# A change to a kernel

A Trainium2 kernel in raw Bass. Each change is traced through the code before it is run; then its result is given, and at the end why.

## The inputs

From the reference program:

~~~python
kernel_name = 'mk_recurrent_d2_jaxref_r8_7e23df'
~~~

The reference program's inputs, by name, type and shape:

~~~text
L0_attn_x: float32 [2, 1024, 128]
L0_ffn_signatures_raw: float32 [64, 128]
L0_ffn_knot_values: float32 [8]
L0_ffn_temperature: float32 [1]
L0_ffn_compress_w1: float32 [128, 32]
L0_ffn_compress_b1: float32 [32]
L0_ffn_compress_w2: float32 [32, 2]
L0_ffn_compress_b2: float32 [2]
L0_ffn_spline_w1: float32 [64, 2, 16]
L0_ffn_spline_b1: float32 [64, 16]
L0_ffn_spline_w2: float32 [64, 16, 1]
L0_ffn_spline_b2: float32 [64, 1]
L0_ffn_directions: float32 [64, 128]
L0_ffn_norm_gamma: float32 [128]
L0_ffn_norm_beta: float32 [128]
L0_ffn_output_scale: float32 [1]
L1_attn_W_q: float32 [128, 128]
L1_attn_W_k: float32 [128, 128]
L1_attn_W_v: float32 [128, 128]
L1_attn_W_o: float32 [128, 128]
L1_attn_gn_weight: float32 [128]
L1_attn_gn_bias: float32 [128]
L1_ffn_gate_w: float32 [128, 8]
L1_ffn_gate_b: float32 [8]
L1_ffn_w1: float32 [8, 128, 512]
L1_ffn_b1: float32 [8, 512]
L1_ffn_w2: float32 [8, 512, 128]
L1_ffn_b2: float32 [8, 128]
~~~

## The kernel

This version passes the check below. Parts that the changes do not touch are left out, as marked.

~~~python
from contextlib import ExitStack
import concourse.bass as bass
from concourse import mybir
F32 = mybir.dt.float32
BF16 = mybir.dt.bfloat16
U32 = mybir.dt.uint32
ALU = mybir.AluOpType
ACT = mybir.ActivationFunctionType
AX = mybir.AxisListType
P = 128
D = 128
NB, SEQ = 2, 1024
N = NB * SEQ
NT = N // P
TB = SEQ // P
QT = 4
NQ = NT // QT
QW = QT * P
EPS = 1e-5
NTILES, TPC = 64, 8
NCL = NTILES // TPC
NKNOT = 8
COMP, GRID = 32, 16
NSC = NTILES + NCL
TW1, TB1, TW2, TB2, TDIR = 0, 2 * GRID, 3 * GRID, 4 * GRID, 4 * GRID + 1
TABW = TDIR + D
H, DH = 16, 8
C = 32
CT, CQ, CB = P // C, QW // C, SEQ // C
NG, GH = 4, 4
NE, CAP, F = 8, 80, 512
FT = F // P
SLOTS = NE * CAP
NOWHERE = 2 * N
CONST_COLS = {}
def _layout():
    at = 0
# ... lines 38 to 44 stand in the diff
CONST_W = _layout()
def kernel_program(nc, L0_attn_x, L0_ffn_signatures_raw, L0_ffn_knot_values, L0_ffn_temperature,
                   L0_ffn_compress_w1, L0_ffn_compress_b1, L0_ffn_compress_w2, L0_ffn_compress_b2,
                   L0_ffn_spline_w1, L0_ffn_spline_b1, L0_ffn_spline_w2, L0_ffn_spline_b2,
                   L0_ffn_directions, L0_ffn_norm_gamma, L0_ffn_norm_beta, L0_ffn_output_scale,
# ... lines 50 to 54 left out
    with ExitStack() as ctx:
        def sb(name, shape, dt=F32):
            return ctx.enter_context(nc.sbuf_tensor(name, shape, dt))
        def sem(name):
            return ctx.enter_context(nc.semaphore(name))
        bank = [ctx.enter_context(nc.psum_tensor(f"bank{i}", [P, 512], F32)) for i in range(8)]
        bank_filled = [sem(f"bank{i}_filled") for i in range(8)]
        bank_emptied = [sem(f"bank{i}_emptied") for i in range(8)]
        cst = sb("cst", [P, CONST_W])
        def K(name, parts=P):
            at, w = CONST_COLS[name]
            return cst[0:parts, at:at + w]
        x = sb("x", [P, NT, D])
        xn = sb("xn", [P, NT, D + 1])
        prob = sb("prob", [P, NT, D])
        xnT = sb("xnT", [P, N])
        pT = sb("pT", [P, N])
        ebuf = sb("ebuf", [P, 2, TB, QW])
        stats = sb("stats", [P, NT, 6])
        mv = sb("mv", [P, NT, 2])
        veps = sb("veps", [P, NT])
        rstd = sb("rstd", [P, NT])
        sumexp = sb("sumexp", [P, NT])
        rsum = sb("rsum", [P, NT])
        lse = sb("lse", [P, NT])
        nlse = sb("nlse", [P, NT])
        negent = sb("negent", [P, NT])
        nexp = sb("nexp", [P, NT])
        s0 = sb("s0", [P, NT, D + 1])
        ratio = sb("ratio", [P, NT])
# ... lines 85 to 90 left out
        temp = sb("temp", [P, 2])
        cw1 = sb("cw1", [P, COMP])
        cb1 = sb("cb1", [COMP, 1])
        cw2 = sb("cw2", [COMP, 2])
        cb2 = sb("cb2", [P, 2])
        hT_room = sb("hT_room", [P, N])
        hT = hT_room[0:COMP, :]
        comp = sb("comp", [P, NT, 2])
        table = sb("table", [NTILES, TABW])
        gamma = sb("gamma", [P, D])
        beta = sb("beta", [P, D])
        oscale = sb("oscale", [P, 1])
# ... lines 103 to 108 left out
        sel8 = sb("sel8", [P, NT, 8])
# ... lines 110 to 113 left out
        small = sb("small", [P, 6, NT * 8])
# ... lines 115 to 117 left out
        xn2 = sb("xn2", [P, NT, D])
        wT = sb("wT", [P, 4, P])
        wraw = xn2[:, 0:4, :]
# ... lines 121 to 128 left out
        gpt = sb("gpt", [P, 3, NT])
        idx_f = sb("idx_f", [CAP, NE, 6])
        idx_t = sb("idx_t", [CAP, 3, NE])
# ... lines 132 to 137 stand in the diff
        xn2T = xnT
        w1 = sb("w1", [P, NE, F])
        w2 = sb("w2", [P, NE, FT, D])
        kexp = pT[:, :].rearrange("p (c a) -> p c a", c=CQ)
        qexp = ebuf[:, 0].rearrange("p a b -> p (a b)")[:, NG * QW:2 * NG * QW].rearrange("p (c a) -> p c a", c=CQ)
        vexp = [hT_room[:, :].rearrange("p (c a) -> p c a", c=CQ),
                xn[:, :, :].rearrange("p a b -> p (a b)")[:, 0:N].rearrange("p (c a) -> p c a", c=CQ)]
        smask = ebuf[:, 0].rearrange("p a b -> p (a b)")[:, 0:NG * QW].rearrange("p (c g i) -> p c g i", c=CQ, g=NG)
# ... lines 146 to 151 left out
        def q_keep(q):
            return cal_a[:, :, :, :].rearrange("p a b c -> p (a b c)")[:, QW * (q % 2):QW * (q % 2) + QW]
        kd = y[:, 0:TB, :]
        vtok = sc[:, :, :].rearrange("p a b -> p (a b)")[:, 0:TB * D].rearrange("p (t d) -> p t d", t=TB)
        kvm = prob[:, 0:TB, :].rearrange("p a b -> p (a b)").rearrange("p (e c) -> p e c", e=C)
        state = prob[:, TB:NT, :].rearrange("p a b -> p (a b)").rearrange("p (e c) -> p e c", e=C)
        dtab = s0[:, :, :].rearrange("p a b -> p (a b)")[:, 0:C * CB]
        yT = oneT_room
        slot_mask = picked_room[:, :].bitcast(BF16).rearrange("p (t s) -> p t s", t=NT)
        g_tok = picked_room[:, 0:NT * D].rearrange("p (t d) -> p t d", t=NT)
        ident_in = sem("ident_in")
# ... lines 163 to 168 stand in the diff
        dve_step = sem("dve_step")
        pool_step = sem("pool_step")
        var_ready = sem("var_ready")
        rstd_ready = sem("rstd_ready")
        xn_ready = sem("xn_ready")
        exp_ready = sem("exp_ready")
        lse_ready = sem("lse_ready")
        nlse_ready = sem("nlse_ready")
        p_ready = sem("p_ready")
        negent_ready = sem("negent_ready")
# ... lines 179 to 184 left out
        cal_in = sem("cal_in")
        cal_exp = sem("cal_exp")
# ... lines 187 to 189 left out
        silu_ready = sem("silu_ready")
        x2_ready = sem("x2_ready")
        xn2_ready = sem("xn2_ready")
        rows_stored = sem("rows_stored")
# ... lines 194 to 209 left out
        g_in = [sem(f"g_in{q}") for q in range(NQ)]
# ... lines 211 to 215 left out
        quarters = range(NQ)
        turns = {
            0: ["sigT", "xnT0", "xnT2", "oneT0", "oneT2", "xn2T0", "xn2T2", "b1T", "QT0", "vrep0.1", "vrep0.3", "QT1", "vrep1.1", "vrep1.3",
# ... lines 219 to 228 stand in the diff
        last = {2: ["s2_2"], 3: ["s2_3"], 4: ["gn1"], 5: ["gd1"]}
        for i in range(NG):
# ... lines 231 to 237 stand in the diff
        def psum(name):
            return bank[turn[name][0]]
        def free(pe, name):
            b, n = turn[name]
            assert in_order[b].pop(0) == name, name
            if n:
                pe.wait_ge(bank_emptied[b], n)
            return bank[b]
        def filled(eng, name):
            b, n = turn[name]
            eng.wait_ge(bank_filled[b], n + 1)
            return bank[b]
        def moved(eng, name):
            b, n = turn[name]
            eng.wait_ge(bank_emptied[b], n + 1)
        block = ctx.enter_context(nc.Block())
        def bc(ap, shape):
            return ap.to_broadcast(shape)
        @block.sync
        def _(sp):
            i0, iw = CONST_COLS["ident"]
            xr = L0_attn_x.rearrange("b (t p) d -> p (b t) d", p=P)
            for q in range(NQ):
                sp.dma_start(x[:, QT * q:QT * q + QT, :], xr[:, QT * q:QT * q + QT, :]).then_inc(x_in[q], 16)
# ... lines 262 to 267 stand in the diff
            sp.dma_start(gnw[:, 1:2], L1_attn_gn_bias.unsqueeze(1)).then_inc(w_in, 16)
            sp.dma_start(gate_w[:, :], L1_ffn_gate_w).then_inc(w_in, 16)
            sp.dma_start(gate_b[:, :], L1_ffn_gate_b.partition_broadcast(P)).then_inc(w_in, 16)
            sp.dma_start(b1raw[:, :], L1_ffn_b1.rearrange("e (f p) -> (e f) p", p=P)).then_inc(w_in, 16)
            sp.dma_start(b2r[:, :, :], L1_ffn_b2.partition_broadcast(CAP)).then_inc(moe_in, 16)
            sp.dma_start(w1[:, :, :], L1_ffn_w1.rearrange("e d f -> d e f")).then_inc(moe_in, 16)
            sp.dma_start(w2[:, :, :, :], L1_ffn_w2.rearrange("e (f p) d -> p e f d", p=P)).then_inc(moe_in, 16)
# ... lines 275 to 283 stand in the diff
            for q in range(NQ):
                sp.dma_start(g_tok[:, QT * q:QT * q + QT, :], growv[:, QT * q:QT * q + QT, :]).then_inc(g_in[q], 16)
            outr = out_rows.rearrange("(t p) d -> p t d", p=P)
# ... lines 287 to 293 stand in the diff
        def _(pool):
            n_step = [0]
            def link(ins):
                n_step[0] += 1
                ins.then_inc(pool_step, 1)
                pool.wait_ge(pool_step, n_step[0])
            uses = [0]
            def inv_sqrt(out_ap, var_ap, n, parts=P):
# ... lines 302 to 312 stand in the diff
            for b in range(NB):
                ts = slice(TB * b, TB * b + TB)
                inv_sqrt(rstd[:, ts], mv[:, ts, 1], TB)
                pool.wait_ge(yhat_ready, b + 1)
# ... lines 317 to 332 stand in the diff
            inv_sqrt(gns[:, 0, 6:7], gns[:, 0, 5:6], 1)
            pool.wait_ge(silu2_ready, 1)
            pool.wait_ge(zeros_stored, 16)
# ... lines 336 to 338 left out
            inv_sqrt(gns[:, 1, 6:7], gns[:, 1, 5:6], 1)
        @block.scalar
        def _(act):
# ... lines 342 to 358 stand in the diff
                act.wait_ge(xn_ready, q + 2)
                act.activation(prob[:, ts, :], xn[:, ts, 0:D], ACT.Exp).then_inc(exp_ready, 1)
                filled(act, f"xnT{q}")
                act.activation(xnT[:, QW * q:QW * q + QW], psum(f"xnT{q}")[:, :], ACT.Copy).then_inc(bank_emptied[turn[f"xnT{q}"][0]], 1)
            for q in range(NQ):
                filled(act, f"sc{q}")
                act.activation(sc[:, QT * q:QT * q + QT, :], psum(f"sc{q}")[:, :].rearrange("p (a b) -> p a b", a=QT)[:, :, 0:NSC],
                               ACT.Copy).then_inc(bank_emptied[turn[f"sc{q}"][0]], 1)
            act.wait_ge(temp_ready, 1)
            moved(act, "sc3")
            act.activation(small[:, 0, :].rearrange("p (a b) -> p a b", b=8), sc[:, :, NTILES:NSC], ACT.Exp,
                           scale=temp[:, 1:2]).then_inc(cal_exp, 1)
            act.wait_ge(p_ready, NQ)
            act.activation(lse[:, :], sumexp[:, :], ACT.Ln).then_inc(lse_ready, 1)
# ... lines 373 to 381 stand in the diff
                    filled(act, f"A{QT * (half - 1) - 1}")
                for j in range(TB):
                    filled(act, f"S{b}.{h}.{j}")
                    act.activation(ebuf[:, half % 2, j, :], psum(f"S{b}.{h}.{j}")[:, :], ACT.Exp,
                                   bias=nlse[:, TB * b + j:TB * b + j + 1]).then_inc(bank_emptied[2 + j % 2], 1)
            def attention_copy(h):
                for i in range(QT):
                    t = QT * h + i
                    filled(act, f"A{t}")
                    act.activation(s0[:, t, :], psum(f"A{t}")[:, 0:D + 1], ACT.Copy).then_inc(bank_emptied[4 + t % 2], 1)
            def ffn_silu(b):
                act.wait_ge(yaff_ready, b + 1)
# ... lines 394 to 411 stand in the diff
            for i in range(8):
# ... lines 413 to 425 stand in the diff
                act.activation(xn2T[:, QW * q:QW * q + QW], psum(f"xn2T{q}")[:, :], ACT.Copy).then_inc(bank_emptied[turn[f"xn2T{q}"][0]], 1)
            def output_copy(q):
                filled(act, f"y{q}")
                act.activation(yT[:, QW * q:QW * q + QW], psum(f"y{q}")[:, :], ACT.Copy).then_inc(bank_emptied[7], 1)
            def value_copies(b):
                for k in range(2):
                    q = 2 * b + k
                    filled(act, f"vtok{q}")
                    act.activation(vtok[:, QT * k:QT * k + QT, :], psum(f"vtok{q}")[:, :].rearrange("p (a b) -> p a b", a=QT),
                                   ACT.Copy).then_inc(bank_emptied[turn[f"vtok{q}"][0]], 1)
            def spread(q):
                filled(act, f"KT{q}")
                if q:
                    filled(act, f"R{q - 1}.{NG - 1}")
                for m in range(GH):
                    ins = act.activation(kexp[:, :, C * m:C * m + C], psum(f"KT{q}")[:, :].rearrange("p (c j) -> p c j", c=CQ),
                                         ACT.Copy, scale=K("mask_k")[:, m:m + 1])
                ins.then_inc(bank_emptied[1], 1)
# ... lines 444 to 458 left out
            act.activation(b1T[:, :], psum("b1T")[:, 0:NE * FT], ACT.Copy).then_inc(bank_emptied[0], 1)
            act.wait_ge(lg_ready, 1)
            act.activation(small[:, 1, :], small[:, 0, :], ACT.Exp).then_inc(lgexp_ready, 1)
# ... lines 462 to 478 left out
        def _(pe):
            idt = K("ident")
            pe.wait_ge(ident_in, 16)
            def done(ins, name):
                ins.then_inc(bank_filled[turn[name][0]], 1)
# ... lines 484 to 497 left out
            for q in range(NQ):
                pe.wait_ge(xn_ready, q + 2)
                transposes(f"xnT{q}", [xn[:, QT * q + i, 0:D] for i in range(QT)])
                if q == 1:
                    pe.wait_ge(sigT_ready, 1)
# ... lines 503 to 509 stand in the diff
                ob = free(pe, f"h0_{q}")
                done(pe.matmul(ob[0:COMP, :], cw1[:, :], xnT[:, QW * q:QW * q + QW], start=True, stop=True), f"h0_{q}")
            def components():
                ob = free(pe, "comp")
                for t in range(NT):
                    if t % QT == 0:
                        moved(pe, f"h0_{t // QT}")
                    ins = pe.matmul(ob[:, 2 * t:2 * t + 2], hT[:, P * t:P * t + P], cw2[:, :], start=True, stop=True)
                done(ins, "comp")
            def scores(b, h):
                for j in range(TB):
                    name = f"S{b}.{h}.{j}"
                    ob = free(pe, name)
                    t = TB * b + j
                    done(pe.matmul(ob[:, :], xnT[:, P * t:P * t + P], pT[:, SEQ * b + QW * h:SEQ * b + QW * h + QW],
                                   start=True, stop=True), name)
            def values(b, h):
                half = 2 * b + h
                for i in range(QT):
                    t = QT * half + i
                    ob = free(pe, f"A{t}")
                    for j in range(TB):
                        if i == 0:
                            moved(pe, f"S{b}.{h}.{j}")
                        ins = pe.matmul(ob[:, 0:D + 1], ebuf[:, half % 2, j, P * i:P * i + P], xn[:, TB * b + j, :],
                                        start=(j == 0), stop=(j == TB - 1))
                    done(ins, f"A{t}")
            def pick_rows():
                pe.wait_ge(onehot_ready, 1)
                for q in range(NQ):
                    transposes(f"oneT{q}", [onehot[:, QT * q + i, :] for i in range(QT)])
                for i in range(NT // 2):
                    name = f"pick{i}"
                    ob = free(pe, name)
                    moved(pe, f"oneT{2 * i // QT}")
                    for k in range(2):
# ... lines 546 to 571 stand in the diff
                for t in range(TB * b, TB * b + TB):
                    if t % QT == 0:
                        moved(pe, f"xn2T{t // QT}")
                    ins = pe.matmul(ob[:, NE * t:NE * t + NE], xn2T[:, P * t:P * t + P], gate_w[:, :], start=True, stop=True)
                if b == NB - 1:
# ... lines 577 to 588 left out
            def chunk_products(b):
                for k in range(2):
                    moved(pe, f"ktok{2 * b + k}")
                    moved(pe, f"vtok{2 * b + k}")
                for c in range(CT):
                    ob = free(pe, f"KV{b}.{c}")
                    rows = slice(C * c, C * c + C)
                    for t in range(TB):
                        for g in range(NG):
                            cols = slice(C * g, C * g + C)
                            ins = pe.matmul(ob[cols, C * t:C * t + C], kd[rows, t, cols], vtok[rows, t, cols],
                                            start=True, stop=True, tile_position=(C * c, C * g))
                    done(ins, f"KV{b}.{c}")
# ... lines 602 to 676 left out
            def expert_out(e):
                name = f"eo{e // 2}"
                ob = free(pe, name) if e % 2 == 0 else psum(name)
# ... lines 680 to 689 left out
                    t = QT * q + i
                    ins = pe.matmul(ob[:, P * i:P * i + P], yT[:, P * t:P * t + P], wT[:, 3, :], start=True, stop=True)
                done(ins, f"s2_{q}")
# ... lines 693 to 701 stand in the diff
            chunk_scores(0)
            chunk_inputs(1)
            chunk_outputs(0)
# ... lines 705 to 707 left out
            chunk_products(1)
# ... lines 709 to 734 left out
        def _(dve):
            n_step = [0]
            def link(ins):
                n_step[0] += 1
                ins.then_inc(dve_step, 1)
                dve.wait_ge(dve_step, n_step[0])
# ... lines 741 to 745 left out
            def tile_stats(src, ts):
                for t in ts:
                    ins = dve.bn_stats(stats[:, t, :], src[:, t, 0:D])
                link(ins)
                for t in ts:
                    ins = dve.bn_aggr(mv[:, t, :], stats[:, t, :])
                return variances(ins)
            def normalize(q):
                dve.wait_ge(rstd_ready, q + 1)
# ... lines 755 to 773 left out
            dve.tensor_copy(sigT[:, 0:NTILES], psum("sigT")[:, 0:NTILES]).then_inc(bank_emptied[0], 1)
# ... lines 775 to 777 left out
            dve.scalar_tensor_tensor(out=sigT[:, NTILES:NSC], in0=clsum[:, 0:NCL], scalar=0.0, in1=clsum[:, NCL:2 * NCL],
                                     op0=ALU.is_gt, op1=ALU.subtract).then_inc(sigT_ready, 1)
# ... lines 780 to 783 left out
            link(dve.tensor_scalar(temp[:, 0:1], temp[:, 0:1], 1e-6, None, ALU.add))
            link(dve.reciprocal(temp[:, 1:2], temp[:, 0:1]))
            dve.tensor_scalar(temp[:, 1:2], temp[:, 1:2], -1.0, None, ALU.mult).then_inc(temp_ready, 1)
            link(dve.tensor_tensor(dknots[:, 0:7], knots[:, 1:8], knots[:, 0:7], ALU.subtract))
            for q in quarters:
                ts = slice(QT * q, QT * q + QT)
                dve.wait_ge(exp_ready, q + 1)
                link(dve.tensor_reduce(sumexp[:, ts], prob[:, ts, :], AX.X, ALU.add))
                link(dve.reciprocal(rsum[:, ts], sumexp[:, ts]))
                dve.tensor_tensor(prob[:, ts, :], prob[:, ts, :], bc(rsum[:, ts].unsqueeze(2), [P, QT, D]), ALU.mult).then_inc(p_ready, 1)
            W = NT * 8
            rows = lambda i: small[:, i, :]
            r3 = lambda i: small[:, i, :].rearrange("p (a b) -> p a b", b=8)
            def calibrate(n):
                dve.wait_ge(cal_exp, n + 1)
                link(dve.tensor_scalar(rows(1), rows(0), 1.0, None, ALU.add))
                link(dve.reciprocal(rows(1), rows(1)))
                link(dve.tensor_scalar(rows(1), rows(1), float(NKNOT - 1), None, ALU.mult))
                ge = cal_a[:, :, :, :].rearrange("p t a b -> p (t a) b")
                hot = cal_b[:, :, :, :].rearrange("p t a b -> p (t a) b")
                part = cal_a[:, :, :, :].rearrange("p t a b -> p (t a) b")[:, :, 0:7]
                link(dve.tensor_tensor(ge, bc(rows(1).unsqueeze(2), [P, W, 8]), bc(K("thr").unsqueeze(1), [P, W, 8]), ALU.is_ge))
                link(dve.tensor_tensor(hot, ge[:, :, 0:7], ge[:, :, 1:8], ALU.subtract))
                link(dve.tensor_reduce(rows(2), ge[:, :, 1:7], AX.X, ALU.add))
                link(dve.tensor_tensor(rows(1), rows(1), rows(2), ALU.subtract))
                link(dve.tensor_tensor(part, hot, bc(dknots[:, 0:7].unsqueeze(1), [P, W, 7]), ALU.mult))
                link(dve.tensor_reduce(rows(2), part, AX.X, ALU.add))
                link(dve.tensor_tensor(part, hot, bc(knots[:, 0:7].unsqueeze(1), [P, W, 7]), ALU.mult))
                link(dve.tensor_reduce(rows(3), part, AX.X, ALU.add))
                link(dve.tensor_tensor(rows(1), rows(1), rows(2), ALU.mult))
                link(dve.tensor_tensor(gate8[:, :, :].rearrange("p a b -> p (a b)"), rows(1), rows(3), ALU.add))
            def first_max(out8, values):
# ... lines 816 to 819 left out
                return dve.tensor_tensor(out8, r3(4), bc(row16[:, 0, :].unsqueeze(2), [P, NT, 8]), ALU.is_equal)
            calibrate(0)
            link(first_max(ohc[:, :, :], gate8[:, :, :]))
            link(dve.tensor_tensor(cal_a[:, :, :, :], sc[:, :, 0:NTILES].rearrange("p t (c l) -> p t c l", c=NCL),
                                   bc(ohc[:, :, :].unsqueeze(3), [P, NT, NCL, TPC]), ALU.mult))
            dve.tensor_reduce(sel8[:, :, :], cal_a[:, :, :, :].rearrange("p t c l -> p t l c"), AX.X, ALU.add).then_inc(cal_in, 1)
            calibrate(1)
            link(first_max(ohl[:, :, :], gate8[:, :, :]))
            dve.tensor_tensor(onehot[:, :, :].rearrange("p t (c l) -> p t c l", c=NCL),
                              bc(ohc[:, :, :].unsqueeze(3), [P, NT, NCL, TPC]),
                              bc(ohl[:, :, :].unsqueeze(2), [P, NT, NCL, TPC]), ALU.mult).then_inc(onehot_ready, 1)
            filled(dve, "comp")
            dve.tensor_tensor(comp[:, :, :], psum("comp")[:, 0:2 * NT].rearrange("p (a b) -> p a b", b=2),
                              bc(cb2[:, :].unsqueeze(1), [P, NT, 2]), ALU.add).then_inc(bank_emptied[6], 1)
# ... lines 834 to 845 stand in the diff
            col = lambda at: picked[:, :, at:at + GRID]
            dve.tensor_tensor(spl[:, 0], col(TW1), bc(comp[:, :, 0:1], [P, NT, GRID]), ALU.mult)
            link(dve.tensor_tensor(spl[:, 1], col(TW1 + GRID), bc(comp[:, :, 1:2], [P, NT, GRID]), ALU.mult))
            link(dve.tensor_tensor(spl[:, 0], spl[:, 0], spl[:, 1], ALU.add))
            link(dve.tensor_tensor(spl[:, 0], spl[:, 0], col(TB1), ALU.add))
            link(dve.scalar_tensor_tensor(out=spl[:, 1], in0=spl[:, 0], scalar=0.0, in1=col(TW2), op0=ALU.max, op1=ALU.mult))
# ... lines 852 to 858 stand in the diff
                    ins = dve.scalar_tensor_tensor(out=y[:, t, :], in0=picked[:, t, TDIR:TABW], scalar=row16[:, 1, t:t + 1],
                                                   in1=xn[:, t, 0:D], op0=ALU.mult, op1=ALU.add)
                link(ins)
                n = tile_stats(y, tr)
                dve.wait_ge(rstd_ready, n)
# ... lines 864 to 893 stand in the diff
            dve.tensor_tensor(r3(2), psum("lg")[:, 0:W].rearrange("p (a b) -> p a b", b=NE),
                              bc(gate_b[:, :].unsqueeze(1), [P, NT, NE]), ALU.add).then_inc(bank_emptied[6], 1)
            moved(dve, "lg")
            link(dve.tensor_reduce(row16[:, 2, :], r3(2), AX.X, ALU.max))
            dve.tensor_tensor(r3(0), r3(2), bc(row16[:, 2, :].unsqueeze(2), [P, NT, NE]), ALU.subtract).then_inc(lg_ready, 1)
            dve.wait_ge(lg_ready, 1)
            first_max(ohc[:, :, :], r3(0)).then_inc(exp_mask_ready, 1)
            def chunk_products(b):
                for c in range(CT):
                    filled(dve, f"KV{b}.{c}")
                    dve.tensor_tensor(kvm.rearrange("p e (t c) -> p e t c", c=CT)[:, :, :, c],
                                      psum(f"KV{b}.{c}")[:, 0:C * TB].rearrange("p (t e) -> p e t", e=C),
                                      bc(K("mask_kv").unsqueeze(2), [P, C, TB]), ALU.mult).then_inc(bank_emptied[2 + c], 1)
            def chunk_states(b):
                for c in range(CT):
# ... lines 909 to 911 left out
                dve.tensor_tensor_scan(flat(state), dtab, flat(kvm), 0.0, ALU.mult, ALU.add).then_inc(state_ready, 1)
            def chunk_operands(q):
# ... lines 914 to 916 left out
                dve.tensor_tensor(q_keep(q).rearrange("p (c i) -> p c i", c=CQ), psum(f"QT{q}")[:, :].rearrange("p (c i) -> p c i", c=CQ),
                                  bc(K("decay_q").unsqueeze(1), [P, CQ, C]), ALU.mult).then_inc(bank_emptied[0], 1)
                moved(dve, f"QT{q}")
                for i in range(QT):
                    name = f"vrep{q}.{i}"
                    filled(dve, name)
                    dve.tensor_tensor(vexp[q % 2][:, CT * i:CT * i + CT, :], psum(name)[:, :].rearrange("p (c a) -> p c a", c=CT),
                                      bc(K("mask_v").unsqueeze(1), [P, CT, P]), ALU.mult).then_inc(bank_emptied[turn[name][0]], 1)
            def chunk_decays(q):
                if q:
                    filled(dve, f"y{q - 1}")
                for k in range(QT):
                    name = f"R{q}.{k}"
                    filled(dve, name)
                    dve.tensor_tensor(smask[:, CT * k:CT * k + CT, :, :].rearrange("p c g i -> p c (g i)"),
                                      psum(name)[:, :].rearrange("p (c a) -> p c a", c=CT),
                                      bc(K("decay_s").unsqueeze(1), [P, CT, P]), ALU.mult).then_inc(bank_emptied[2 + k], 1)
            def dispatch_positions():
                filled(dve, "tot")
                dve.tensor_copy(rows(3).rearrange("p (e t) -> p e t", e=NE),
                                psum("tot")[:, 0:W].rearrange("p (t e) -> p e t", e=NE)).then_inc(bank_emptied[7], 1)
                moved(dve, "tot")
                link(dve.tensor_tensor_scan(rows(4), K("reset"), rows(3), 0.0, ALU.mult, ALU.add))
                link(dve.tensor_tensor(rows(5), rows(4), rows(3), ALU.subtract))
                filled(dve, "cum")
                dve.tensor_tensor(r3(2), psum("cum")[:, 0:W].rearrange("p (t e) -> p t e", e=NE),
                                  rows(5).rearrange("p (e t) -> p t e", e=NE), ALU.add).then_inc(bank_emptied[6], 1)
# ... lines 944 to 951 left out
            def slot_masks():
                for t in range(NT):
                    dve.tensor_scalar(slot_mask[:, t, :], K("iota"), slotv[:, t:t + 1], None, ALU.is_equal).then_inc(slotmask_ready, 1)
# ... lines 955 to 957 left out
                dve.tensor_copy(info[:, :, 0:2], K("ids").rearrange("p (t k) -> p t k", k=2))
# ... lines 959 to 964 left out
            def slot_indices():
                filled(dve, "idx")
                dve.tensor_copy(idx_f[:, :, :], psum("idx")[0:CAP, 0:8 * NE].rearrange("p (e k) -> p e k", e=NE)[:, :, 0:6])\
                    .then_inc(bank_emptied[6], 1)
# ... lines 969 to 974 left out
                link(dve.tensor_tensor(idx_t[:, 2, :], idx_t[:, 1, :], K("oob", CAP), ALU.mult))
# ... lines 976 to 982 left out
            def norm_middle(b):
                gv = lambda a, w=1: gns[:, b, a:a + w]
                filled(dve, f"gn{b}")
                dve.tensor_copy(gv(2, 2), psum(f"gn{b}")[:, 0:2]).then_inc(bank_emptied[turn[f"gn{b}"][0]], 1)
                moved(dve, f"gn{b}")
                link(dve.tensor_tensor(gv(8), gv(0), gv(2), ALU.subtract))
                dve.tensor_tensor(gv(4), gv(8), gv(8), ALU.mult).then_inc(gn_dev, 1)
            def norm_end(b):
                gv = lambda a, w=1: gns[:, b, a:a + w]
                filled(dve, f"gd{b}")
                dve.tensor_tensor(gv(5), psum(f"gd{b}")[:, 0:1], gv(3), ALU.add).then_inc(bank_emptied[turn[f"gd{b}"][0]], 1)
                moved(dve, f"gd{b}")
                n = variances(dve.tensor_copy(gv(9), gv(5)))
                dve.wait_ge(rstd_ready, n)
# ... lines 997 to 1000 left out
            def gather_copies():
                for h in range(2):
                    filled(dve, f"xgT{h}")
                    dve.tensor_copy(xgT[:, 4 * h:4 * h + 4, :], psum(f"xgT{h}")[:, 0:4 * CAP].rearrange("p (e c) -> p e c", e=4))\
                        .then_inc(bank_emptied[turn[f"xgT{h}"][0]], 1)
            def hidden_sum(e):
                name = f"h{e}"
                filled(dve, name)
                dve.tensor_tensor(hb[:, e % 4], psum(name)[:, 0:FT * CAP].rearrange("p (f c) -> p f c", f=FT),
                                  bc(b1T[:, FT * e:FT * e + FT].unsqueeze(2), [P, FT, CAP]), ALU.add)\
                    .then_inc(bank_emptied[turn[name][0]], 1)
            def expert_sum(h):
                es = slice(2 * h, 2 * h + 2)
                filled(dve, f"eo{h}")
                dve.tensor_tensor(eo[:, es, :], psum(f"eo{h}")[0:CAP, 0:2 * D].rearrange("p (e d) -> p e d", e=2), b2r[:, es, :], ALU.add)\
                    .then_inc(bank_emptied[0], 1)
# ... lines 1017 to 1022 left out
            def finish(q):
                ts = slice(QT * q, QT * q + QT)
                filled(dve, f"s2_{q}")
                dve.wait_ge(g_in[q], 16)
                dve.tensor_tensor(g_tok[:, ts, :], psum(f"s2_{q}")[:, :].rearrange("p (a b) -> p a b", a=QT), g_tok[:, ts, :], ALU.mult)\
                    .then_inc(bank_emptied[turn[f"s2_{q}"][0]], 1)
                moved(dve, f"s2_{q}")
                dve.tensor_tensor(x[:, ts, :], x[:, ts, :], g_tok[:, ts, :], ALU.add).then_inc(fin_ready, 1)
# ... lines 1031 to 1065 left out
def constants():
    import numpy as np
    p = np.arange(P)
    gamma = 1.0 - 2.0 ** (-5.0 - np.arange(H))
# ... lines 1070 to 1075 left out
    for g in range(NG):
        c["decay_s"][:, C * g:C * g + C] = np.where(i[None, :] >= j[:, None], gamma[GH * g + m][:, None] ** -j[:, None], 0)
# ... lines 1078 to 1081 left out
    c["decay_k"][:] = gamma[p // DH][None, :] ** (C - j)[:, None]
    c["decay_q"][:] = gamma[p // DH][:, None] ** i[None, :] / np.sqrt(DH)
    c["gamma_c"][:] = gamma[p // DH][:, None] ** C
    c["thr"][:] = [-1] + list(range(1, NKNOT - 1)) + [1e30]
    c["rev"][:] = np.arange(NE, 0, -1)
    c["slot0"][:] = CAP * np.arange(NE) - 1
# ... lines 1088 to 1094 stand in the diff
        c["repeat"][:, P * k:P * k + P] = p[:, None] == C * k + (p % C)[None, :]
    return np.concatenate([c[k] for k in CONST_COLS], axis=1).astype(np.float32)
_INS = ['L0_attn_x', 'L0_ffn_signatures_raw', 'L0_ffn_knot_values', 'L0_ffn_temperature', 'L0_ffn_compress_w1',
        'L0_ffn_compress_b1', 'L0_ffn_compress_w2', 'L0_ffn_compress_b2', 'L0_ffn_spline_w1', 'L0_ffn_spline_b1',
        'L0_ffn_spline_w2', 'L0_ffn_spline_b2', 'L0_ffn_directions', 'L0_ffn_norm_gamma', 'L0_ffn_norm_beta',
        'L0_ffn_output_scale', 'L1_attn_W_q', 'L1_attn_W_k', 'L1_attn_W_v', 'L1_attn_W_o', 'L1_attn_gn_weight',
# ... lines 1101 to 1119 left out
~~~

## The check

Each version is built for the chip and then run in the instruction-level simulator with its race detector on. The run must end, and the outputs must be finite and agree with the reference within bounds. A version can fail by a data race, a semaphore race, a deadlock, NaN or inf, wrong values, a read of memory that it has not written, or a refusal by the build. The simulator fills memory that was never written with NaN and refuses most reads of bytes that still belong to an earlier tile.

## Change 1, to the kernel above

~~~diff
--- before.py
+++ after.py
@@ -38,7 +38,7 @@
     for name, width in (("ident", P), ("tri", P), ("ones", P), ("avg8", P), ("decay_s", NG * C),
                         ("mask_v", P), ("mask_kv", C), ("mask_k", GH), ("mask_q", NG), ("decay_k", P), ("decay_q", C),
                         ("gamma_c", 1), ("thr", NKNOT), ("rev", NE), ("slot0", NE), ("iota", SLOTS),
-                        ("ids", NT * 2), ("neghalf", NT), ("oob", NE), ("reset", NE * NT), ("repeat", CT * P)):
+                        ("ids", NT * 2), ("oob", NE), ("reset", NE * NT), ("repeat", CT * P)):
         CONST_COLS[name] = (at, width)
         at += width
     return at
@@ -132,6 +132,7 @@
         idx_load = sb("idx_load", [CAP, NE], U32)
         idx_store = sb("idx_store", [CAP, NE], U32)
         gprob = sb("gprob", [CAP, NE])
+        neghalf = sb("neghalf", [P, NT])
         zeros = sb("zeros", [P, D])
         gns = sb("gns", [P, NB, 16])
         gnst = sb("gnst", [P, NQ, 6])
@@ -163,6 +164,7 @@
         consts_in = sem("consts_in")
         x_in = [sem(f"x_in{q}") for q in range(NQ)]
         sig_in = sem("sig_in")
+        hidden_in = sem("hidden_in")
         ffn_in = sem("ffn_in")
         w_in = sem("w_in")
         moe_in = sem("moe_in")
@@ -219,10 +221,10 @@
                 "ktok3", "QT2", "vrep2.1", "vrep2.3", "eo0", "eo1", "QT3", "vrep3.1", "vrep3.3", "eo2", "eo3"],
             1: ["xnT1", "xnT3", "pT0", "pT2", "wT", "oneT1", "oneT3", "xn2T1", "xn2T3", "KT0", "KT1", "ktok2", "KT2",
                 "xgT0", "h0", "h2", "h4", "h6", "KT3", "s2_1"],
-            6: ["sc0", "sc2", "pT1", "h0_0", "h0_2", "comp"] + [f"pick{i}" for i in range(0, NT // 2, 2)]
+            6: ["sc0", "sc2", "h0_0", "h0_2", "comp"] + [f"pick{i}" for i in range(0, NT // 2, 2)]
                + ["lg", "cum", "vrep0.0", "vrep0.2", "vrep1.0", "vrep1.2", "idx", "vtok3", "vrep2.0", "vrep2.2", "xgT1", "h1", "h3", "gn0", "gd0",
                   "h5", "h7", "vrep3.0", "vrep3.2", "s2_0"],
-            7: ["sc1", "sc3", "pT3", "h0_1", "h0_3"] + [f"pick{i}" for i in range(1, NT // 2, 2)]
+            7: ["sc1", "sc3", "h0_1", "h0_3"] + [f"pick{i}" for i in range(1, NT // 2, 2)]
                + ["vtok0", "tot", "y0", "vtok2", "y1", "y2", "y3"],
         }
         extra = {2: ["ktok0"], 3: ["ktok1"], 4: ["vtok1"], 5: []}
@@ -231,7 +233,7 @@
             if i < 2:
                 head = [f"S{b}.{h}.{j}" for b in range(NB) for h in range(2) for j in range(i, TB, 2)]
             else:
-                head = [f"A{t}" for t in range(i - 2, NT, 2)]
+                head = [f"pT{2 * i - 3}"] + [f"A{t}" for t in range(i - 2, NT, 2)]
             turns[2 + i] = head + extra[2 + i] + [f"KV0.{i}", f"R0.{i}", f"R1.{i}", f"KV1.{i}", f"R2.{i}", f"R3.{i}"] + last[2 + i]
         turn = {name: (b, n) for b, names in turns.items() for n, name in enumerate(names)}
         in_order = {b: list(names) for b, names in turns.items()}
@@ -262,6 +264,16 @@
                 if q == 0:
                     sp.dma_start(cst[:, i0:i0 + iw], consts[:, i0:i0 + iw]).then_inc(ident_in, 16)
             sp.dma_start(cst[:, iw:], consts[:, iw:]).then_inc(consts_in, 16)
+            for dst, src in ((cw2[:, :], L0_ffn_compress_w2), (cb2[:, :], L0_ffn_compress_b2.partition_broadcast(P)),
+                             (oscale[:, :], L0_ffn_output_scale.partition_broadcast(P)),
+                             (gamma[:, :], L0_ffn_norm_gamma.partition_broadcast(P)),
+                             (beta[:, :], L0_ffn_norm_beta.partition_broadcast(P)),
+                             (table[:, TW1:TB1], L0_ffn_spline_w1.rearrange("t i g -> t (i g)")),
+                             (table[:, TB1:TW2], L0_ffn_spline_b1),
+                             (table[:, TW2:TB2], L0_ffn_spline_w2.rearrange("t g o -> t (g o)")),
+                             (table[:, TB2:TDIR], L0_ffn_spline_b2),
+                             (table[:, TDIR:TABW], L0_ffn_directions)):
+                sp.dma_start(dst, src).then_inc(ffn_in, 16)
             for j, w in enumerate((L1_attn_W_q, L1_attn_W_k, L1_attn_W_v, L1_attn_W_o)):
                 sp.dma_start(wraw[:, j, :], w).then_inc(w_in, 16)
             sp.dma_start(gnw[:, 0:1], L1_attn_gn_weight.unsqueeze(1)).then_inc(w_in, 16)
@@ -275,9 +287,9 @@
             sp.wait_ge(zeros_ready, 1)
             sp.dma_start(rows_g.rearrange("(t p) d -> p t d", p=P), bc(zeros[:, :].unsqueeze(1), [P, NT, D])).then_inc(zeros_stored, 16)
             rows = rows_xn2.rearrange("(t p) w -> p t w", p=P)
-            for b in range(NB):
-                ts = slice(TB * b, TB * b + TB)
-                sp.wait_ge(xn2_ready, b + 1)
+            for q in range(NQ):
+                ts = slice(QT * q, QT * q + QT)
+                sp.wait_ge(xn2_ready, q + 1)
                 sp.dma_start(rows[:, ts, :], xn2[:, ts, :]).then_inc(rows_stored, 16)
             sp.wait_ge(g_stored, 16 * NE)
             growv = rows_g.rearrange("(t p) d -> p t d", p=P)
@@ -287,7 +299,7 @@
             for q in range(NQ):
                 sp.wait_ge(fin_ready, q + 1)
                 sp.dma_start(outr[:, QT * q:QT * q + QT, :], x[:, QT * q:QT * q + QT, :]).then_inc(out_stored, 16)
-            sp.wait_ge(rows_stored, 16 * NB)
+            sp.wait_ge(rows_stored, 16 * NQ)
             sp.wait_ge(zeros_stored, 16)
             sp.wait_ge(out_stored, 16 * NQ)
         @block.gpsimd
@@ -302,11 +314,11 @@
                 uses[0] += 1
                 pool.wait_ge(var_ready, uses[0])
                 link(pool.tensor_scalar(veps[0:parts, 0:n], var_ap, EPS, None, ALU.add))
-                pool.tensor_tensor(out_ap, veps[0:parts, 0:n], K("neghalf")[0:parts, 0:n], ALU.pow).then_inc(rstd_ready, 1)
+                pool.tensor_tensor(out_ap, veps[0:parts, 0:n], neghalf[0:parts, 0:n], ALU.pow).then_inc(rstd_ready, 1)
                 pool.wait_ge(rstd_ready, uses[0])
+            link(pool.memset(neghalf[:, :], -0.5))
             pool.memset(xn[:, :, D:D + 1], 1.0).then_inc(xn_ready, 1)
             pool.memset(zeros[:, :], 0.0).then_inc(zeros_ready, 1)
-            pool.wait_ge(consts_in, 16)
             for q in range(NQ):
                 ts = slice(QT * q, QT * q + QT)
                 inv_sqrt(rstd[:, ts], mv[:, ts, 1], QT)
@@ -317,16 +329,17 @@
                 link(pool.tensor_tensor(y[:, ts, :], y[:, ts, :], bc(gamma[:, :].unsqueeze(1), [P, TB, D]), ALU.mult))
                 pool.tensor_tensor(y[:, ts, :], y[:, ts, :], bc(beta[:, :].unsqueeze(1), [P, TB, D]), ALU.add)\
                     .then_inc(yaff_ready, 1)
-            for b in range(NB):
-                ts = slice(TB * b, TB * b + TB)
-                inv_sqrt(rstd[:, ts], mv[:, ts, 1], TB)
-                if b == 0:
-                    pool.wait_ge(x2_ready, 1)
+            for q in range(NQ):
+                ts = slice(QT * q, QT * q + QT)
+                inv_sqrt(rstd[:, ts], mv[:, ts, 1], QT)
+                if q == 1:
+                    pool.wait_ge(consts_in, 16)
+                    pool.wait_ge(x2_ready, 2)
                     link(pool.memset(dtab, 0.0))
                     link(pool.tensor_scalar(dtab, dtab, K("gamma_c"), None, ALU.add))
                     pool.memset(dtab.rearrange("p (e c) -> p e c", c=CB)[:, :, 0:1], 0.0).then_inc(dtab_ready, 1)
             pool.wait_ge(idx_ready, 1)
-            pool.wait_ge(rows_stored, 16 * NB)
+            pool.wait_ge(rows_stored, 16 * NQ)
             for e in range(NE):
                 pool.indirect_dma_start(xg[:, e, :], None, rows_xn2, bass.IndirectOffsetOnAxis(ap=idx_load[:, e:e + 1], axis=0))\
                     .then_inc(xg_in, 16)
@@ -342,17 +355,8 @@
             act.dma_start(sig[:, 0, :], L0_ffn_signatures_raw).then_inc(sig_in, 16)
             act.dma_start(temp[:, 0:1], L0_ffn_temperature.partition_broadcast(P)).then_inc(temp_in, 16)
             act.dma_start(knots[:, :], L0_ffn_knot_values.partition_broadcast(P)).then_inc(temp_in, 16)
-            for dst, src in ((cw1[:, :], L0_ffn_compress_w1), (cb1[:, :], L0_ffn_compress_b1.unsqueeze(1)),
-                             (cw2[:, :], L0_ffn_compress_w2), (cb2[:, :], L0_ffn_compress_b2.partition_broadcast(P)),
-                             (oscale[:, :], L0_ffn_output_scale.partition_broadcast(P)),
-                             (gamma[:, :], L0_ffn_norm_gamma.partition_broadcast(P)),
-                             (beta[:, :], L0_ffn_norm_beta.partition_broadcast(P)),
-                             (table[:, TW1:TB1], L0_ffn_spline_w1.rearrange("t i g -> t (i g)")),
-                             (table[:, TB1:TW2], L0_ffn_spline_b1),
-                             (table[:, TW2:TB2], L0_ffn_spline_w2.rearrange("t g o -> t (g o)")),
-                             (table[:, TB2:TDIR], L0_ffn_spline_b2),
-                             (table[:, TDIR:TABW], L0_ffn_directions)):
-                act.dma_start(dst, src).then_inc(ffn_in, 16)
+            act.dma_start(cw1[:, :], L0_ffn_compress_w1).then_inc(hidden_in, 16)
+            act.dma_start(cb1[:, :], L0_ffn_compress_b1.unsqueeze(1)).then_inc(hidden_in, 16)
             act.preload_act_table(ACT.Exp)
             for q in range(NQ):
                 ts = slice(QT * q, QT * q + QT)
@@ -373,9 +377,20 @@
             act.wait_ge(lse_ready, 1)
             act.activation(nlse[:, :], lse[:, :], ACT.Copy, scale=-1.0).then_inc(nlse_ready, 1)
             act.wait_ge(nlse_ready, 1)
-            for q in range(NQ):
+            def hidden_gelu0(q):
+                filled(act, f"h0_{q}")
+                act.activation(hT[:, QW * q:QW * q + QW], psum(f"h0_{q}")[0:COMP, :], ACT.Gelu, bias=cb1[:, 0:1])\
+                    .then_inc(bank_emptied[turn[f"h0_{q}"][0]], 1)
+            def probability_copy(q):
                 filled(act, f"pT{q}")
                 act.activation(pT[:, QW * q:QW * q + QW], psum(f"pT{q}")[:, :], ACT.Copy).then_inc(bank_emptied[turn[f"pT{q}"][0]], 1)
+            act.wait_ge(hidden_in, 16 * 2)
+            hidden_gelu0(0)
+            hidden_gelu0(1)
+            probability_copy(0)
+            probability_copy(1)
+            hidden_gelu0(2)
+            hidden_gelu0(3)
             def attention_exps(b, h):
                 half = 2 * b + h
                 if half >= 2:
@@ -394,18 +409,14 @@
                 ts = slice(TB * b, TB * b + TB)
                 act.activation(y[:, ts, :], y[:, ts, :], ACT.Silu).then_inc(silu_ready, 1)
             attention_exps(0, 0)
+            probability_copy(2)
+            probability_copy(3)
+            act.wait_ge(cal_in, 1)
+            act.activation(small[:, 0, :], sel8[:, :, :].rearrange("p a b -> p (a b)"), ACT.Exp, scale=temp[:, 1:2]).then_inc(cal_exp, 1)
             filled(act, "wT")
             act.activation(wT[:, :, :].rearrange("p a b -> p (a b)"), psum("wT")[:, :], ACT.Copy).then_inc(bank_emptied[1], 1)
             attention_copy(0)
-            act.wait_ge(ffn_in, 16 * 12)
-            for q in range(NQ):
-                filled(act, f"h0_{q}")
-                act.activation(hT[:, QW * q:QW * q + QW], psum(f"h0_{q}")[0:COMP, :], ACT.Gelu, bias=cb1[:, 0:1])\
-                    .then_inc(bank_emptied[turn[f"h0_{q}"][0]], 1)
-            act.wait_ge(cal_in, 1)
-            act.activation(small[:, 0, :], sel8[:, :, :].rearrange("p a b -> p (a b)"), ACT.Exp, scale=temp[:, 1:2]).then_inc(cal_exp, 1)
             attention_exps(0, 1)
-            attention_copy(1)
             moved(act, "comp")
             cflat = comp[:, :, :].rearrange("p a b -> p (a b)")
             act.activation(cflat, cflat, ACT.Tanh).then_inc(comp_ready, 1)
@@ -413,13 +424,14 @@
                 filled(act, f"pick{i}")
                 act.activation(picked[:, 2 * i:2 * i + 2, :], psum(f"pick{i}")[:, 0:2 * TABW].rearrange("p (a b) -> p a b", a=2),
                                ACT.Copy).then_inc(bank_emptied[turn[f"pick{i}"][0]], 1)
+            attention_copy(1)
             attention_exps(1, 0)
+            attention_exps(1, 1)
             act.wait_ge(negent_ready, 1)
             act.activation(nexp[:, :], negent[:, :], ACT.Exp, scale=-1.0).then_inc(nexp_ready, 1)
             ffn_silu(0)
+            ffn_silu(1)
             attention_copy(2)
-            attention_exps(1, 1)
-            ffn_silu(1)
             attention_copy(3)
             def transposed_copy(q):
                 filled(act, f"xn2T{q}")
@@ -503,7 +515,7 @@
                 if q:
                     signature_scores(q - 1)
             signature_scores(NQ - 1)
-            for q in range(NQ):
+            def probabilities(q):
                 pe.wait_ge(p_ready, q + 1)
                 transposes(f"pT{q}", [prob[:, QT * q + i, :] for i in range(QT)])
             def hidden(q):
@@ -546,26 +558,33 @@
                         t = 2 * i + k
                         ins = pe.matmul(ob[:, TABW * k:TABW * k + TABW], oneT[:, P * t:P * t + P], table[:, :], start=True, stop=True)
                     done(ins, name)
+            pe.wait_ge(hidden_in, 16 * 2)
+            hidden(0)
+            hidden(1)
+            probabilities(0)
+            probabilities(1)
+            hidden(2)
+            hidden(3)
             moved(pe, "pT1")
             scores(0, 0)
+            probabilities(2)
+            probabilities(3)
             pe.wait_ge(w_in, 16 * 9)
             transposes("wT", [wraw[:, j, :] for j in range(4)])
             values(0, 0)
-            pe.wait_ge(ffn_in, 16 * 12)
-            for q in quarters:
-                hidden(q)
             scores(0, 1)
+            pe.wait_ge(ffn_in, 16 * 10)
             components()
+            pick_rows()
             values(0, 1)
-            pick_rows()
             moved(pe, "pT3")
             scores(1, 0)
+            scores(1, 1)
             values(1, 0)
-            scores(1, 1)
             values(1, 1)
             def layer1_input(b):
-                pe.wait_ge(xn2_ready, b + 1)
                 for q in (2 * b, 2 * b + 1):
+                    pe.wait_ge(xn2_ready, q + 1)
                     transposes(f"xn2T{q}", [xn2[:, QT * q + i, :] for i in range(QT)])
             def router_logits(b):
                 ob = free(pe, "lg") if b == 0 else psum("lg")
@@ -693,9 +712,9 @@
             layer1_input(0)
             keys_values(0)
             router_logits(0)
+            chunk_products(0)
             layer1_input(1)
             router_logits(1)
-            chunk_products(0)
             transposes("b1T", [b1raw[:, :]])
             count_experts()
             chunk_inputs(0)
@@ -834,12 +853,6 @@
             for q in quarters:
                 filled(dve, f"oneT{q}")
                 dve.tensor_copy(oneT[:, QW * q:QW * q + QW], psum(f"oneT{q}")[0:NTILES, :]).then_inc(bank_emptied[q % 2], 1)
-            dve.wait_ge(p_ready, NQ)
-            dve.wait_ge(lse_ready, 1)
-            for t in range(NT):
-                ins = dve.scalar_tensor_tensor(out=y[:, t, :], in0=xn[:, t, 0:D], scalar=lse[:, t:t + 1], in1=prob[:, t, :],
-                                               op0=ALU.subtract, op1=ALU.mult, accum_out=negent[:, t:t + 1])
-            ins.then_inc(negent_ready, 1)
             for i in (6, 7):
                 moved(dve, f"pick{i}")
             dve.wait_ge(comp_ready, 1)
@@ -852,7 +865,6 @@
             link(dve.tensor_reduce(row16[:, 1, :], spl[:, 1], AX.X, ALU.add))
             link(dve.tensor_tensor(row16[:, 1, :], row16[:, 1, :], picked[:, :, TB2], ALU.add))
             link(dve.tensor_scalar(row16[:, 1, :], row16[:, 1, :], oscale[:, 0:1], None, ALU.mult))
-            dve.wait_ge(negent_ready, 1)
             for b in range(NB):
                 tr = range(TB * b, TB * b + TB)
                 for t in tr:
@@ -864,30 +876,39 @@
                 for t in tr:
                     ins = dve.tensor_scalar(y[:, t, :], y[:, t, :], mv[:, t, 0:1], rstd[:, t:t + 1], ALU.subtract, ALU.mult)
                 ins.then_inc(yhat_ready, 1)
+            dve.wait_ge(p_ready, NQ)
+            dve.wait_ge(lse_ready, 1)
+            for t in range(NT):
+                ins = dve.scalar_tensor_tensor(out=xn2[:, t, :], in0=xn[:, t, 0:D], scalar=lse[:, t:t + 1], in1=prob[:, t, :],
+                                               op0=ALU.subtract, op1=ALU.mult, accum_out=negent[:, t:t + 1])
+            ins.then_inc(negent_ready, 1)
             def decayed_keys(b):
                 for k in range(2):
                     q = 2 * b + k
                     filled(dve, f"ktok{q}")
                     dve.tensor_tensor(kd[:, QT * k:QT * k + QT, :], psum(f"ktok{q}")[:, :].rearrange("p (a b) -> p a b", a=QT),
                                       bc(K("decay_k").unsqueeze(1), [P, QT, P]), ALU.mult).then_inc(bank_emptied[turn[f"ktok{q}"][0]], 1)
+            dve.wait_ge(negent_ready, 1)
             dve.wait_ge(nexp_ready, 1)
-            for b in range(NB):
-                ts = slice(TB * b, TB * b + TB)
-                for t in (TB * b + TB - 2, TB * b + TB - 1):
+            for q in quarters:
+                ts = slice(QT * q, QT * q + QT)
+                for t in (QT * q + QT - 2, QT * q + QT - 1):
                     moved(dve, f"A{t}")
                 link(dve.tensor_tensor(ratio[:, ts], s0[:, ts, D], nexp[:, ts], ALU.mult))
                 link(dve.reciprocal(ratio[:, ts], ratio[:, ts]))
                 link(dve.tensor_tensor(ratio[:, ts], ratio[:, ts], nexp[:, ts], ALU.mult))
-                link(dve.tensor_tensor(s0[:, ts, 0:D], s0[:, ts, 0:D], bc(ratio[:, ts].unsqueeze(2), [P, TB, D]), ALU.mult))
-                dve.wait_ge(silu_ready, b + 1)
-                link(dve.tensor_tensor(s0[:, ts, 0:D], s0[:, ts, 0:D], y[:, ts, :], ALU.mult))
+                dve.wait_ge(silu_ready, q // 2 + 1)
+                for t in range(QT * q, QT * q + QT):
+                    ins = dve.scalar_tensor_tensor(out=s0[:, t, 0:D], in0=s0[:, t, 0:D], scalar=ratio[:, t:t + 1], in1=y[:, t, :],
+                                                   op0=ALU.mult, op1=ALU.mult)
+                link(ins)
                 dve.tensor_tensor(x[:, ts, :], x[:, ts, :], s0[:, ts, 0:D], ALU.add).then_inc(x2_ready, 1)
-                dve.wait_ge(x2_ready, b + 1)
-                n = tile_stats(x, range(TB * b, TB * b + TB))
-                if b:
+                dve.wait_ge(x2_ready, q + 1)
+                n = tile_stats(x, range(QT * q, QT * q + QT))
+                if q == NQ - 1:
                     decayed_keys(0)
                 dve.wait_ge(rstd_ready, n)
-                for t in range(TB * b, TB * b + TB):
+                for t in range(QT * q, QT * q + QT):
                     ins = dve.tensor_scalar(xn2[:, t, :], x[:, t, :], mv[:, t, 0:1], rstd[:, t:t + 1], ALU.subtract, ALU.mult)
                 ins.then_inc(xn2_ready, 1)
             filled(dve, "lg")
@@ -1088,7 +1109,6 @@
     c["iota"][:] = np.arange(SLOTS)
     c["ids"][:, 0::2] = p[:, None]
     c["ids"][:, 1::2] = P * np.arange(NT)
-    c["neghalf"][:] = -0.5
     c["oob"][:] = NOWHERE + p[:, None] * NE + np.arange(NE)
     c["reset"][:] = np.arange(NE * NT) % NT != 0
     for k in range(CT):
~~~

### Trace

1. Hunks in order.
- `neghalf` leaves the constant columns. It becomes an SBUF tensor `[P, NT]` that Pool fills.
- New semaphore `hidden_in`.
- `pT1` and `pT3` move from banks 6 and 7 to the heads of banks 4 and 5.
- Ten weight DMAs move to SP on `ffn_in`; cw1 and cb1 stay on ACT with `hidden_in`.
- Row stores go from 2 halves to 4 quarters (`xn2_ready`, `rows_stored`).
- Pool loses its early `consts_in` wait. Its second loop runs per quarter, and the `dtab` build moves to q == 1.
- ACT reorders gelus, pT copies, attention copies, exps and silus.
- PE reorders `hidden`, `probabilities`, `pick_rows`, `scores(1,1)` and `chunk_products(0)`.
- DVE's entropy pass moves after yhat and dumps into `xn2`. The x2 loop runs per quarter with a fused multiply. The `neghalf` fill in `constants` goes.

2. DMA counts. The SP list is cw2, cb2, oscale, gamma, beta and five table pieces: 10, and PE waits `16 * 10`. `hidden_in` has 2 DMAs, and PE and ACT both wait `16 * 2`. Every wait is on the full total, so no partial count can satisfy it. DVE reads cb2 after `filled(dve, "comp")`, and PE waited `ffn_in` before `components()`. Pool reads gamma after `yhat_ready`, which follows the picks and so the same wait. cb1 is read by ACT behind its own wait.

3. `neghalf`. The first Pool instruction is `link(pool.memset(neghalf[:, :], -0.5))`, and link waits for completion. That settles the cross-core caution, and `inv_sqrt` reads afterwards. The column goes from both the layout and the fill, and K goes by name. Growth is 64 bytes, offset by 64 in cst.

4. Banks 4 and 5. For i=2, `2 * i - 3` is 1; for i=3 it is 3. Bank 4 runs pT1 (0), A0 (1), A2 (2), up to A14 (8), then vtok1. `free("A0")` waits `bank_emptied[4]` >= 1, which `probability_copy(1)` gives through `turn`. A1 waits bank 5 >= 1, from `probability_copy(3)`. PE frees pT3 in `probabilities(3)`, before `values(0, 0)`, so the `in_order` assertion holds. Bank 1 runs pT0, pT2, wT, oneT1, and PE issues them in that order. Banks 6 and 7: h0_0 waits for sc2 and h0_1 for sc3. ACT copied every xnT before any sc, so `hidden(q)` reads finished columns.

5. Start of ACT against PE. PE: hidden 0,1, pT0, pT1, hidden 2,3, scores(0,0), pT2, pT3, wT, values(0,0). ACT: gelu 0,1, copies 0,1, gelu 2,3, exps(0,0), copies 2,3, cal_in, wT, attention_copy(0). h0_2 needs gelu 0, which is earlier on ACT. S0.0.2 needs the exp of S0.0.0, given. Can `cal_in` stall ACT for ever? DVE gives it after calibrate(0), which needs the first `cal_exp` and p; ACT finished its part before. No cycle.

6. Middle. PE: scores(0,1), components, pick_rows, values(0,1), scores(1,0), scores(1,1), values(1,0), values(1,1). ACT: exps(0,1), comp, Tanh, 8 pick copies, attention_copy(1), exps(1,0), exps(1,1), negent, silus, copies 2 and 3. onehot needs `cal_exp` 2, given before wT. A6 needs A4 copied, in attention_copy(1), after picks that PE has already issued. exps(1,0) waits for A3, and exps(1,1) waits A{4*2-1} = A7; both are filled before PE reaches the matching scores, so the ebuf halves are free. A10 waits for A8's copy, behind negent and silu(1). These need DVE's yhat for both b, then Pool's affine steps, and neither needs A8. The suspected cycle does not exist.

7. Entropy dump into `xn2`. `wraw = xn2[:, 0:4, :]` is read by PE's wT transposes. Are these over? DVE waited `moved(dve, "pick7")`. The picks follow wT on PE, matmuls complete in order, and ACT's pick copy follows. The wraw DMAs were awaited through `w_in` 16*9. The later real write of xn2 stands behind `dve.wait_ge(negent_ready, 1)`. y no longer has the dump, so the removed wait before the yhat loop guards nothing.

8. x2 loop by quarter. q=0 waits for A2 and A3; q=1 for A6 and A7; q=3 for A14 and A15. ACT copies tiles in order, so all four are present. silu is `q // 2 + 1`: 1,1,2,2. The fused instruction takes `ratio[:, t:t + 1]`, written by a linked instruction; its operands are all SBUF, and out equals in0 elementwise. The statistics for each quarter call for one `inv_sqrt`: DVE 4+2+4, Pool 4+2+4, before the gns ones. `decayed_keys(0)` at q=3 overwrites y tiles 0..7, last read at q=1.

9. `dtab` covers 1024 elements of s0. Tile 8 starts at 8*129 = 1032, so only tiles 0..7 are hit. `pool.wait_ge(x2_ready, 2)` follows their last read. Quarters 2 and 3 are untouched.

10. Stores. SP waits `xn2_ready` 1..4 and adds 64; Pool and the end both wait `16 * NQ` = 64. layer1_input(b) waits q + 1, for q = 2b and 2b+1.

11. `chunk_products(0)` before `layer1_input(1)`. It waits for ktok0 and ktok1, emptied at DVE's q=3 before xn2_ready 4, without need of xn2T2. It also waits for vtok0 and vtok1 from ACT's `value_copies(0)`. If ACT calls that after transposed_copy(2), there is a cycle. The call order stands in lines 444-458, left out; PE made vtok0 before xn2T2 in the passing order too, so value_copies(0) first fits. KV0.0 to KV0.3 take one bank each of 2..5, so no DVE emptying of KV is needed midway; lg in bank 6 stays apart.

12. Removed `pool.wait_ge(consts_in, 16)`. It formerly ordered the constants ahead of `rstd_ready`, hence ahead of DVE, ACT and PE. Now Pool waits at q == 1, before `K("gamma_c")`. DVE reads `K("thr")` in calibrate(0), much earlier. No printed DVE line waits on `consts_in`; lines 741-745, 755-773, 775-777 and 780-783 are left out and could hold it. Without one there this is a race with the DMA, since, as the Trainium skill's DMA page states, only the completion semaphore orders landed data. Printed lines cannot settle it. Later readers (mask_kv, decay_k, PE's tables) come after DVE's calibrate.

13. Weighing. All printed counts, banks and reuses close. The riskiest new access is the entropy dump over wraw, closed by `moved(dve, f"pick{i}")`. Two residues rest on unseen lines: DVE's own wait for constants, and ACT's place for value_copies(0). The forecast is a pass, with a race on cst as the leading alternative and a deadlock behind it.

Verdict before the run: it passes the check (chance of passing: 75 in 100).

### Result

The version failed with a data race.

~~~text
RaceCondition: Single-core race (core 0)
READ(cst) without proper synchronization with prior op WRITE(cst) that updates consts_in to 16, but this READ only waited on consts_in >= 0. The prior op is SDMA packets on HWDGE queue of SP (qSPDynamicHW) engines 0,1,2,3,4,5,6,7,8,9,10,11,12,13,14,15 (#5 on engine 0).
Prior Instruction I-57 :  SP DMACopy out=[dt.float32@cst_set+128:[[2313, 128], [1, 2185]]] in=[dt.float32@in_consts_set+128:[[2313, 128], [1, 2185]]] queue=qSPDynamicHW mode=Copy oob_is_err=True cce_op=AluOpType.bypass single_packet=False ant_dge_precooked=True  update:S[consts_in]+=16
Current Instruction I-2393 : DVE TensorTensor wait:S[dve_step]>=23 out=[dt.float32@cal_a_set:[[1024, 128], [1, 1024]]] in=[dt.float32@small_set+128:[[768, 128], [1, 128], [0, 8]], dt.float32@cst_set+969:[[2313, 128], [0, 128], [1, 8]]] op=AluOpType.is_ge  update:S[dve_step]++1
~~~

## Trying a fix

Step 12 names this race: I-2393 on DVE is calibrate's `is_ge`, its offset 969 is `K("thr")`, and I-57 is SP's load counted by `consts_in`. The repair is a DVE wait for 16 before `calibrate(0)`, leaving Pool's early wait removed.

~~~diff
--- before.py
+++ after.py
@@ -838,4 +838,5 @@
                 link(dve.tensor_reduce(row16[:, 0, :], r3(4), AX.X, ALU.max))
                 return dve.tensor_tensor(out8, r3(4), bc(row16[:, 0, :].unsqueeze(2), [P, NT, 8]), ALU.is_equal)
+            dve.wait_ge(consts_in, 16)
             calibrate(0)
             link(first_max(ohc[:, :, :], gate8[:, :, :]))
~~~

SP issues the constants load without waiting for DVE, so the new wait cannot close a cycle, and 16 is that load's full count. Later DVE reads follow it in order; PE inherits it through `onehot_ready`, and ACT's `mask_k` read through `xn2_ready` and PE. Pool waits for itself. What remains is the likely but unprinted place of `value_copies(0)`, where a hidden deadlock could show. A pass is expected. Chance of passing: 88 in 100.

The patched version passed the check.

The run confirms that the load of `cst` is ordered ahead of DVE's read in `calibrate` and that no second fault shows in the simulator; the patched version was not run on a chip. The wait cures the fault. It gives up only the overlap of `calibrate(0)` with that load, since Pool still starts its first `inv_sqrt` without the constants. The printed later readers show no other place to mend.

## Why change 1 failed

The rule, from the skill's DMA page: a read of bytes that a DMA writes must be ordered behind that DMA's completion, which its completion semaphore at the full count proves. Before the change, DVE inherited that order through `dve.wait_ge(rstd_ready, q + 1)` in `normalize`, whose calls stand in lines left out, behind Pool's wait. On a chip nothing orders the pair in the failing version either: a late DMA would give wrong thresholds. The DMA is issued early, but that does not guarantee that it lands in time.

The trace in hindsight. Step 12 reached the exact place. The error came in step 13, which treated it as a residue and forecast a pass at 75, leaving room for an unseen DVE wait. The printed evidence leaned the other way: the old Pool wait served `K("neghalf")` and covered DVE indirectly, and the change adds no DVE wait in its place. An open ordering whose only printed protection has been deleted should have outweighed the many closed counts.

Step 1 miscounts one thing without effect: the Pool loop that becomes per-quarter is the third, after the `rstd` loop and the yhat loop. The second doubt, a deadlock over the place of `value_copies(0)` in step 11, did not occur: the patched version adds one wait, leaves that order alone and runs to the end.

To carry over. When a change removes one engine's wait on a DMA semaphore or moves it later, list every other engine's reads of the same buffer and find whether their order came only through that wait.
